# A change to a kernel

A Trainium2 kernel in Tile for eight cores. Each change is traced through the code before it is run; then its result is given, and at the end why.

## The inputs

From the reference program:

~~~python
kernel_name = 'mk_early_fusion_d1_tok_img1024_r4_fcc297'
~~~

The reference program's inputs, by name, type and shape, before any split over the cores:

~~~text
x: bfloat16 [32, 96, 96, 3]
txt: bfloat16 [32, 77, 256]
L0_tok_W: bfloat16 [256, 768]
L0_tok_b: bfloat16 [256]
L0_attn_Wq: bfloat16 [256, 256]
L0_attn_Wk: bfloat16 [256, 256]
L0_attn_Wv: bfloat16 [256, 256]
L0_attn_Wo: bfloat16 [256, 256]
L0_ffn_phi_w: bfloat16 [2048, 256]
L0_ffn_phi_b: bfloat16 [2048]
L0_ffn_expert_w: bfloat16 [64, 256, 256]
L0_ffn_expert_b: bfloat16 [64, 256]
~~~

## The kernel

This version passes the check below. Parts that the changes do not touch are left out, as marked.

~~~python
import numpy as np
import ml_dtypes
import concourse.bass as bass
import concourse.tile as tile
from concourse import mybir
BF = mybir.dt.bfloat16
F32 = mybir.dt.float32
ACTF = mybir.ActivationFunctionType
ALU = mybir.AluOpType
AX = mybir.AxisListType
GROUPS = [list(range(8))]
CORES = ("core_a", "core_b", "hbm")
NB = 4
T = 113
NP = 36
C = 256
NH = 16
DH = 16
# ... lines 19 to 24 stand in the diff
        "txt": (CORES, None, None),
        "L0_ffn_expert_w": (CORES, None, None),
        "L0_ffn_expert_b": (CORES, None),
    }
def _constants():
    bf = ml_dtypes.bfloat16
    ident = np.eye(128, dtype=np.float32)
    rot = np.zeros((128, 128), np.float32)
# ... lines 33 to 35 left out
    sel = (np.arange(128)[:, None] % 32 == np.arange(128)[None, :] % 32).astype(np.float32)
    inv = 1.0 / 10000.0 ** (np.arange(0, DH, 2, dtype=np.float32) / DH)
    freqs = np.arange(T, dtype=np.float32)[:, None] * inv[None, :]
    cos = np.repeat(np.cos(freqs), 2, axis=1).T
# ... lines 40 to 59 stand in the diff
    def run(self):
        ops, by = self.ops, self.by
        users = {o["name"]: [] for o in ops}
        for o in ops:
# ... lines 64 to 74 stand in the diff
                banks += g[1]
                gives.remove(g)
            picked = None
            nxt = []
# ... lines 79 to 95 stand in the diff
                t = min(n for n in nxt if n > t + 1e-9)
# ... lines 97 to 112 stand in the diff
    out = outs[0]
    x, txt = ins["x"], ins["txt"]
# ... lines 115 to 123 stand in the diff
        wk = es.enter_context(tc.sbuf_pool(name="wk", bufs=4))
        wb = es.enter_context(tc.sbuf_pool(name="wb", bufs=2))
        pb = es.enter_context(tc.psum_pool(name="pb", bufs=8))
        def gb():
            return pb.tile([128, 512], F32, name="ps", tag="b")
        def gp(shape, dt=F32):
            return pb.tile(shape, dt, name="ps", tag="b")
# ... lines 131 to 137 stand in the diff
        wraw = sb("wraw", [128, 4, 2, 256])
# ... lines 139 to 286 stand in the diff
        CT = sb("CT", [128, NB, 16, T])
        xsE = phr[:].rearrange("p t d -> p (t d)").rearrange("p (j u d) -> p j u d", j=8, u=2)
        xgE = ph2[:].rearrange("p t d -> p (t d)")[:, 0:4096].rearrange("p (j f) -> p j f", j=8)
        xs = [sb("xs%d" % u, [128, 8, 256]) for u in range(2)]
        xg = [sb("xg%d" % u, [128, 8, 256]) for u in range(2)]
        XT = sb("XT", [128, 2, 2, 128])
        xc = sb("xc", [128, 2, 256], F32)
        mv3 = sb("mv3", [128, 2, 2], F32)
        rs3 = sb("rs3", [128, 2], F32)
        xt = sb("xt", [128, 2, 256])
        ys = sb("ys", [128, 2, 256])
# ... lines 298 to 310 stand in the diff
                    for r in (r0, r0 + 1):
                        R["A", b, r] = gb()
                    for mp in range(4):
                        for r in (r0, r0 + 1):
                            nc.tensor.matmul(
                                R["A", b, r][0:T, mp * T:(mp + 1) * T],
                                qm[r * 32:(r + 1) * 32, mp // 2, mp % 2, b, :], kT[r * 32:(r + 1) * 32, mp // 2, b, :], start=True, stop=True)
                return fn
            def Am(r):
                def fn(e):
                    nc.vector.tensor_reduce(
# ... lines 322 to 330 stand in the diff
                for mp in range(4):
                    nc.tensor.transpose(pm[:, mp, 0:T], nmPs[b][:, mp].rearrange("p r c -> p (r c)"), ident[0:T, 0:T])
# ... lines 333 to 340 stand in the diff
                for r in range(4):
                    R["C", b, r] = gb()
                for r in range(4):
                    nc.tensor.matmul(R["C", b, r][0:T, 0:452], onesm[r * 32:(r + 1) * 32, 0:T], nmT[r * 32:(r + 1) * 32].rearrange("p m t -> p (m t)"), start=True, stop=False)
                for m in range(2):
                    for r in range(4):
                        nc.tensor.matmul(
                            R["C", b, r][0:T, m * 226:m * 226 + 226].rearrange("p (a t) -> p a t", a=2),
                            kT[r * 32:(r + 1) * 32, m, b, :], qm[r * 32:(r + 1) * 32, m, :, b, :], start=False, stop=(m == 1))
            def Cx(r):
# ... lines 351 to 359 stand in the diff
                for h in range(NH):
                    nc.tensor.matmul(po[:, h, :], R["pT", b][:, ((h % 8) // 2) * 4 + (h // 8) * 2 + h % 2, :], va[:, b, h, :], start=True, stop=True)
            def Dr(e):
                nc.vector.reciprocal(rsA[:, b, :], R["D", b][:, :, DH])
# ... lines 364 to 372 stand in the diff
                onf = R["on", b][:].rearrange("p h d -> p (h d)")
                for k in range(2):
                    nc.tensor.transpose(ps[:, k, 0:T], onf[:, k * 128:(k + 1) * 128], ident[0:T, 0:T])
# ... lines 376 to 383 stand in the diff
                for k in range(2):
                    nc.tensor.matmul(ps[:], R["oT", b][:, k, :], wT[:, k, 5, :], start=(k == 0), stop=(k == 1))
            def Fh(e):
                nc.vector.tensor_tensor(h2[:, b, :], R["F", b][:], hbf[:, b, :], ALU.add)
            def Fs(e):
                R["st", b] = wk.tile([T, 6], F32, name="st2")
                R["mv", b] = wk.tile([T, 2], F32, name="mv2")
                nc.vector.bn_stats(R["st", b][:], h2[:, b, :])
                nc.vector.bn_aggr(R["mv", b][:], R["st", b][:])
            def Fl(e):
                R["rs", b] = wk.tile([T, 1], F32, name="rs2")
                nc.scalar.activation(R["rs", b][:], R["mv", b][:, 1:2], ACTF.Ln, bias=epsc[0:T, :])
# ... lines 396 to 406 stand in the diff
                for k in range(2):
# ... lines 408 to 415 stand in the diff
                    R["H", b, u] = ps
                    for k in range(2):
                        nc.tensor.matmul(ps[0:T, :], x2T[:, k, b, :], phT[:, k, u * 512:(u + 1) * 512], start=(k == 0), stop=(k == 1))
                return fn
            def He(u):
                def fn(e):
                    if u == 0:
                        R["Ee", b] = wb.tile([T, 8, PS, 8], BF, name="E")
                    nc.scalar.activation(
                        R["Ee", b][:, u * 2:(u + 1) * 2].rearrange("p j s n -> p j n s"),
# ... lines 426 to 433 stand in the diff
                        R["t1", b] = wb.tile([T, 8, 16, 8], BF, name="t1")
                    E = R["Ee", b]
                    eng = nc.gpsimd if e == "POOL" else nc.vector
                    eng.tensor_tensor(R["t1", b][:, h * 4:h * 4 + 4], E[:, h * 4:h * 4 + 4, 0:16], E[:, h * 4:h * 4 + 4, 16:32], ALU.add)
                return fn
# ... lines 439 to 449 left out
                with nc.allow_low_precision("bf16 softmax weights"):
                    nc.vector.reciprocal(R["rb", b][:].rearrange("p j n -> p (j n)"), t4[:].rearrange("p j n -> p (j n)"))
            def ID(e):
# ... lines 453 to 462 stand in the diff
                    ps = gb()
                    R["J", b, g] = ps
                    for q in range(4):
                        t = g * 4 + q
                        for k in range(2):
                            nc.tensor.matmul(ps[:, q * T:(q + 1) * T], phT[:, k, t * 128:(t + 1) * 128], x2T[:, k, b, :], start=(k == 0), stop=(k == 1))
                return fn
            def Je(g):
                def fn(e):
                    nc.scalar.activation(CT[:, b, g * 4:g * 4 + 4, :].rearrange("p g t -> p (g t)"), R["J", b, g][:, 0:452], ACTF.Exp)
                return fn
# ... lines 474 to 478 left out
            def Jl(e):
                lnC = wk.tile([128, T], F32, name="lnC")
                nc.scalar.activation(lnC[:], R["pc", b][:], ACTF.Ln)
                R["rcb", b] = wk.tile([128, T], BF, name="rcb")
                nc.scalar.activation(R["rcb", b][:], lnC[:], ACTF.Exp, scale=-1.0)
# ... lines 484 to 494 stand in the diff
                R[key, u, j2] = ps
                for jj in range(2):
# ... lines 497 to 504 stand in the diff
            for j2 in range(4):
                xtilde("XE", (0, 1, 2), u, j2, xsE[:, j2 * 2:j2 * 2 + 2, u, :], 0.9)
        for b in range(NB):
            slots(b)
# ... lines 509 to 524 stand in the diff
                nc.tensor.matmul(R["px"][:], ident, xgE[:, r, :], start=(r == 0), stop=False)
        def RL(u):
            def fn(e):
# ... lines 528 to 536 stand in the diff
                st = wk.tile([128, 6], F32, name="st3")
                nc.vector.bn_stats(st[:], xc[:, u, :])
# ... lines 539 to 546 stand in the diff
            return fn
        def Ot(e):
            nc.scalar.activation(xt[:].rearrange("p u d -> p (u d)"), xc[:].rearrange("p u d -> p (u d)"), ACTF.Tanh)
        def Op(e):
            ps = gp([128, 2, 2, 128], BF)
            R["O"] = ps
# ... lines 553 to 566 stand in the diff
                R["P", a] = ps
                for k in range(3):
                    for nl in range(4):
# ... lines 570 to 573 left out
                            nc.tensor.matmul(o, lhs, ewt[:, n, k, :], start=(k == 0), stop=False, tile_position=(0, nl * 32))
                        else:
# ... lines 576 to 590 stand in the diff
                    R["M", b] = gp([T, 256])
                for j in range(8):
                    nc.tensor.matmul(R["M", b][:], CT[:, b, 2 * j + a, :], yg[:, a, j, :], start=(a == 0 and j == 0), stop=(a == 1 and j == 7))
# ... lines 594 to 602 stand in the diff
            incs = [cc.remote_dma_broadcast_einops(og[:, b], ob[:, b], remote_sem=cc.sems[b], repeat="R p f -> S p R f") for b in range(NB)]
            for b in range(NB):
                cc.wait_inc(cc.sems[b], incs[b], acquire=[og[:, b]])
        for b in range(NB):
            nc.sync.dma_start(out.rearrange("(r b) t c -> b t r c", b=NB)[b], og[:, b])
~~~

## The check

Each version is built for the chip and then run in the instruction-level simulator with its race detector on. The run must end, and the outputs must be finite and agree with the reference within bounds. A version can fail by a data race, a semaphore race, a deadlock, NaN or inf, wrong values, a read of memory that it has not written, or a refusal by the build. The simulator fills memory that was never written with NaN and refuses most reads of bytes that still belong to an earlier tile. Tile gives a tile its slot at its first write; tiles of one tag take their slots in the order in which the code first writes them, while other ready work may be reordered; a deadlock over slots is found when the kernel is built.

## Change 1, to the kernel above

~~~diff
--- before.py
+++ after.py
@@ -19,6 +19,7 @@
 NE = 64
 PS = 32
 NS = NE * PS
+SKEW = 3.0
 def input_shard_spec():
     return {
         "x": (CORES, None, None, None),
@@ -40,20 +41,21 @@
     sin = np.repeat(np.sin(freqs), 2, axis=1).T
     cos = np.tile(cos, (8, 1))
     sin = np.tile(sin, (8, 1))
-    mats = np.concatenate([ident, rot, sel, cos, sin], axis=1).astype(bf)
     mask = np.zeros((128, 2), np.float32)
     mask[:, 0] = (np.arange(128) // 16) % 2 == 0
     mask[:, 1] = (np.arange(128) // 16) % 2 == 1
-    return mats, mask
+    return np.concatenate([ident, rot, sel, cos, sin, mask], axis=1).astype(bf)
 class Plan:
     LAT = 0.2
-    def __init__(self, banks):
+    def __init__(self, banks, filler, fill_cost):
         self.ops = []
         self.by = {}
         self.banks = banks
-    def op(self, name, eng, cost, fn, deps=(), take=0, give=0, bias=0.0):
-        o = dict(name=name, eng=eng if isinstance(eng, tuple) else (eng,), cost=cost, fn=fn, deps=[d for d in deps if d],
-                 take=take, give=give, bias=bias, idx=len(self.ops))
+        self.filler = filler
+        self.fill_cost = fill_cost
+    def op(self, name, eng, fn, deps=(), take=0, give=0, bias=0.0):
+        o = dict(name=name, eng=eng, fn=fn, deps=[d for d in deps if d], take=take, give=give, bias=bias, idx=len(self.ops))
+        assert name not in self.by, name
         self.ops.append(o)
         self.by[name] = o
         return name
@@ -64,11 +66,13 @@
             for d in o["deps"]:
                 users[d].append(o)
         rank = {}
-        for o in reversed(ops):
-            rank[o["name"]] = o["cost"] + max([self.LAT + rank[u["name"]] for u in users[o["name"]]], default=0.0)
+        def ranked(o):
+            n = o["name"]
+            if n not in rank:
+                rank[n] = min(o["eng"].values()) + max([self.LAT + ranked(u) for u in users[n]], default=0.0)
+            return rank[n]
         free, done, banks, t = {}, {}, self.banks, 0.0
-        left = list(ops)
-        left.sort(key=lambda o: (-(rank[o["name"]] + o["bias"]), o["idx"]))
+        left = sorted(ops, key=lambda o: (-(ranked(o) + o["bias"]), o["idx"]))
         gives, order = [], []
         while left:
             for g in [g for g in gives if g[0] <= t + 1e-9]:
@@ -79,17 +83,19 @@
             for o in left:
                 if any(d not in done for d in o["deps"]):
                     continue
-                ready = max([done[d][0] + (0.0 if done[d][1] in o["eng"] else self.LAT) for d in o["deps"]], default=0.0)
-                engs = [e for e in o["eng"] if e == "NET" or free.get(e, 0.0) <= t + 1e-9]
-                if ready > t + 1e-9:
-                    nxt.append(ready)
+                best = None
+                for e, c in o["eng"].items():
+                    ready = max([done[d][0] + (0.06 if done[d][1] == e else self.LAT) for d in o["deps"]], default=0.0)
+                    if e != "NET":
+                        ready = max(ready, free.get(e, 0.0))
+                    if best is None or ready + c < best[0]:
+                        best = (ready + c, ready, e)
+                if best[1] > t + 1e-9:
+                    nxt.append(best[1])
                     continue
-                if not engs:
-                    nxt.append(min(free[e] for e in o["eng"]))
+                if o["take"] > banks + 1e-9:
                     continue
-                if o["take"] > banks:
-                    continue
-                picked = (o, engs[0])
+                picked = (o, best[2])
                 break
             if picked is None:
                 nxt += [g[0] for g in gives]
@@ -97,16 +103,23 @@
                 continue
             o, e = picked
             left.remove(o)
-            cost = o["cost"]
-            done[o["name"]] = (t + cost, e)
+            end = t + o["eng"][e]
+            done[o["name"]] = (end, e)
+            if e == "PE":
+                n = int((t - free.get(e, 0.0) - 0.1) / self.fill_cost)
+                order += [(None, e)] * max(n, 0)
             if e != "NET":
-                free[e] = t + cost
+                free[e] = end
             banks -= o["take"]
             if o["give"]:
-                gives.append((t + cost + self.LAT, o["give"]))
+                gives.append((end + self.LAT, o["give"]))
             order.append((o, e))
         for o, e in order:
-            o["fn"](e)
+            if o is None:
+                self.filler()
+            else:
+                o["fn"](e)
+        self.times = {k: v[0] for k, v in done.items()}
         return max(d[0] for d in done.values())
 def kernel(tc, ins, outs):
     nc = tc.nc
@@ -115,9 +128,7 @@
     tokw, tokb = ins["L0_tok_W"], ins["L0_tok_b"]
     phi_w, phi_b = ins["L0_ffn_phi_w"], ins["L0_ffn_phi_b"]
     ew, eb = ins["L0_ffn_expert_w"], ins["L0_ffn_expert_b"]
-    mats_np, mask_np = _constants()
-    mats_d = nc.inline_tensor(mats_np, name="mats")
-    mask_d = nc.inline_tensor(mask_np, name="maskt")
+    mats_d = nc.inline_tensor(_constants(), name="mats")
     import contextlib
     with contextlib.ExitStack() as es:
         wp = es.enter_context(tc.sbuf_pool(name="wts", bufs=1))
@@ -131,7 +142,7 @@
         nc.scalar.preload_act_table_set("natural_log_exp_and_others")
         def sb(name, shape, dt=BF):
             return wp.tile(shape, dt, name=name)
-        mats = sb("mats", [128, 3 * 128 + 2 * T])
+        mats = sb("mats", [128, 3 * 128 + 2 * T + 2])
         mask = sb("mask", [128, 2], F32)
         xr = sb("xr", [96, 2, 576])
         tw = sb("tw", [128, 2, 768])
@@ -139,148 +150,242 @@
         hbf = sb("hbf", [T, NB, C])
         tb = sb("tb", [1, C])
         phr = sb("phr", [128, 16, 256])
-        pbt = sb("pbt", [128, 16])
+        pbr = sb("pbr", [16, 128])
         ewt = sb("ewt", [128, 8, 2, 256])
         ebr = sb("ebr", [1, 8, 256])
-        nc.scalar.dma_start(mats[:], mats_d[:, :])
         nc.sync.dma_start(xr[:], x.rearrange("(t b) (n q l) w c -> (b n q) t (l w c)", t=2, n=6, q=8))
-        nc.scalar.dma_start(tw[:], tokw.rearrange("(o p) k -> p o k", p=128))
+        nc.sync.dma_start(mats[:], mats_d[:, :])
+        nc.sync.dma_start(tw[:], tokw.rearrange("(o p) k -> p o k", p=128))
         nc.gpsimd.dma_start(hbf[NP:T, :, :], txt.rearrange("b t c -> t b c"))
         nc.gpsimd.dma_start(tb[:], tokb.rearrange("(o c) -> o c", o=1))
         for i, nm in enumerate(["Wq", "Wk", "Wv", "Wo"]):
             nc.sync.dma_start(wraw[:, i], ins["L0_attn_" + nm].rearrange("(o p) k -> p o k", p=128))
         nc.sync.dma_start(phr[:], phi_w.rearrange("(t p) d -> p t d", p=128))
-        nc.gpsimd.dma_start(mask[:], mask_d[:, :])
-        with nc.allow_non_contiguous_dma(reason="small bias"):
-            nc.gpsimd.dma_start(pbt[:], phi_b.rearrange("(t p) -> p t", p=128))
+        nc.gpsimd.dma_start(pbr[:], phi_b.rearrange("(t p) -> t p", p=128))
         nc.sync.dma_start(ewt[:], ew.rearrange("n (k p) h -> p n k h", p=128))
         nc.gpsimd.dma_start(ebr[:], eb.rearrange("(o n) h -> o n h", o=1))
         ident = mats[:, 0:128]
         sel = mats[:, 256:384]
         cos = mats[:, 384:384 + T]
         sin = mats[:, 384 + T:384 + 2 * T]
+        zt = sb("zt", [128, 256])
+        nc.vector.memset(zt[:], 0.0)
         ones = sb("ones", [1, 128])
         nc.vector.memset(ones[:], 1.0)
         epsc = sb("epsc", [128, 1], F32)
         nc.vector.memset(epsc[:], 1e-5)
-        evac_i = [0]
-        def evac(o, i):
-            evac_i[0] += 1
-            if evac_i[0] % 2:
+        nhalf = sb("nhalf", [128, 1], F32)
+        nc.vector.memset(nhalf[:], -0.5)
+        xT = sb("xT", [96, 2, 8, 128])
+        nc.vector.memset(xT[:, :, :, 36:64], 0.0)
+        onesm = sb("onesm", [128, T])
+        nc.vector.memset(onesm[:], 1.0)
+        x2 = sb("x2", [T, NB, C + 1])
+        nc.vector.memset(x2[:, :, C:C + 1], 1.0)
+        va = sb("va", [T, NB, NH, DH + 1])
+        nc.gpsimd.memset(va[:, :, :, DH:DH + 1], 1.0)
+        nmPs = [sb("nmP%d" % i, [T, 4, 4, 32]) for i in range(4)]
+        for i in range(4):
+            nc.gpsimd.memset(nmPs[i][:], 0.0)
+        warm = gp([128, 256])
+        R = {}
+        P = Plan(7, lambda: nc.tensor.matmul(warm[:], zt[:, 0:128], zt[:], start=True, stop=True), 0.22)
+        nop = lambda e: None
+        def copier(e, o, i):
+            if e == "DVE":
                 nc.vector.tensor_copy(o, i)
             else:
                 nc.scalar.copy(o, i)
+        for nm, t in (("xr", 2.55), ("mats", 3.0), ("tw", 4.3), ("txt", 4.8), ("w0", 5.2), ("w1", 5.6), ("w2", 6.0), ("w3", 6.4), ("phr", 9.7), ("ew", 13.2)):
+            P.op(nm, {"NET": t}, nop)
         twT = sb("twT", [96, 8, 256])
+        xs2 = sb("xs2", [96, 2, 6, 96])
+        def f_tw(half):
+            def fn(e):
+                ps = gp([96, 4, 256], BF)
+                R["tw", half] = ps
+                for q in range(4):
+                    for o in range(2):
+                        k0 = (half * 4 + q) * 96
+                        nc.tensor.transpose(ps[:, q, o * 128:(o + 1) * 128], tw[:, o, k0:k0 + 96], ident)
+            return fn
+        def f_twe(half):
+            return lambda e: copier(e, twT[:, half * 4:half * 4 + 4, :], R["tw", half][:])
+        def f_xs(t):
+            return lambda e: nc.vector.tensor_copy(xs2[:, t].rearrange("p n (l k) -> p l n k", l=2), xr[:, t].rearrange("p (l n k) -> p l n k", l=2, n=6))
+        def f_xt(t):
+            def fn(e):
+                ps = gp([96, 6, 96], BF)
+                R["xt", t] = ps
+                for n2 in range(6):
+                    nc.tensor.transpose(ps[:, n2, :], xs2[:, t, n2], ident[0:96, 0:96])
+            return fn
+        def f_xte(t, b):
+            def fn(e):
+                dst = xT[:, t, :, b * 64:b * 64 + 36].rearrange("p q (n m) -> p n m q", m=6)
+                src = R["xt", t][:].rearrange("p m (b n q) -> p b n m q", b=2, n=6)[:, b]
+                copier(e, dst, src)
+            return fn
+        def f_emb(t):
+            def fn(e):
+                ps = gp([128, 256])
+                R["emb", t] = ps
+                nc.tensor.matmul(ps[0:100, :], ones[0:1, 0:100], tb[:], start=True, stop=False)
+                for q in range(8):
+                    nc.tensor.matmul(ps[0:100, :], xT[:, t, q, 0:100], twT[:, q, :], start=False, stop=(q == 7))
+            return fn
+        def f_embe(t, b):
+            return lambda e: copier(e, hbf[0:NP, 2 * t + b, :], R["emb", t][b * 64:b * 64 + 36, :])
+        for t in range(2):
+            P.op(("xs", t), {"DVE": 0.22}, f_xs(t), ["xr"])
+            P.op(("xt", t), {"PE": 0.3}, f_xt(t), [("xs", t), "mats"], take=1)
+            for b in range(2):
+                P.op(("xte", t, b), {"DVE": 0.37, "ACT": 0.3}, f_xte(t, b), [("xt", t)], give=0.5)
         for half in range(2):
-            ps = gp([96, 4, 256], BF)
-            for q in range(4):
-                for o in range(2):
-                    k0 = (half * 4 + q) * 96
-                    nc.tensor.transpose(ps[:, q, o * 128:(o + 1) * 128], tw[:, o, k0:k0 + 96], ident)
-            evac(twT[:, half * 4:half * 4 + 4, :], ps[:])
-        xs2 = sb("xs2", [96, 2, 6, 96])
+            P.op(("tw", half), {"PE": 0.47}, f_tw(half), ["tw", "mats"], take=1)
+            P.op(("twe", half), {"DVE": 0.6, "ACT": 0.9}, f_twe(half), [("tw", half)], give=1)
         for t in range(2):
-            nc.vector.tensor_copy(xs2[:, t].rearrange("p n (l k) -> p l n k", l=2), xr[:, t].rearrange("p (l n k) -> p l n k", l=2, n=6))
-        xT = sb("xT", [96, 2, 8, 128])
-        nc.gpsimd.memset(xT[:], 0.0)
-        for t in range(2):
-            ps = gp([96, 6, 96], BF)
-            for n2 in range(6):
-                nc.tensor.transpose(ps[:, n2, :], xs2[:, t, n2], ident[0:96, 0:96])
+            P.op(("emb", t), {"PE": 1.1}, f_emb(t), [("twe", 0), ("twe", 1), ("xte", t, 0), ("xte", t, 1), "txt"], take=1)
             for b in range(2):
-                dst = xT[:, t, :, b * 64:b * 64 + 36].rearrange("p q (n m) -> p n m q", m=6)
-                src = ps[:].rearrange("p m (b n q) -> p b n m q", b=2, n=6)[:, b]
-                evac(dst, src)
-        pe_ps = gp([128, 2, 256])
-        for t in range(2):
-            for q in range(8):
-                nc.tensor.matmul(pe_ps[0:100, t, :], xT[:, t, q, 0:100], twT[:, q, :], start=(q == 0), stop=False)
-            nc.tensor.matmul(pe_ps[0:100, t, :], ones[0:1, 0:100], tb[:], start=False, stop=True)
-        hv = hbf[0:NP].rearrange("p (t b) c -> p t b c", b=2)
-        evac(hv[:, :, 0, :], pe_ps[0:36])
-        evac(hv[:, :, 1, :], pe_ps[64:100])
+                P.op(("embe", t, b), {"DVE": 0.33, "ACT": 0.27}, f_embe(t, b), [("emb", t)], give=0.5)
         wT = sb("wT", [128, 2, 6, 256])
+        def f_wr(wi, ih):
+            def fn(e):
+                ps = gp([128, 2, 256])
+                R["wr", wi, ih] = ps
+                for oh in range(2):
+                    nc.tensor.matmul(ps[:, oh, :], wraw[:, wi, oh, ih * 128:(ih + 1) * 128], mats[:, 0:256], start=True, stop=True)
+            return fn
+        def f_wre(wi, ih):
+            return lambda e: copier(e, wT[:, ih, 2 * wi:2 * wi + 2, :].rearrange("p r (o c) -> p o r c", o=2), R["wr", wi, ih][:].rearrange("p o (r c) -> p o r c", r=2))
+        def f_wt(wi):
+            def fn(e):
+                ps = gp([128, 2, 256], BF)
+                R["wt", wi] = ps
+                for ih in range(2):
+                    for oh in range(2):
+                        nc.tensor.transpose(ps[:, ih, oh * 128:(oh + 1) * 128], wraw[:, wi, oh, ih * 128:(ih + 1) * 128], ident)
+            return fn
+        def f_wte(wi):
+            return lambda e: copier(e, wT[:, :, 2 + wi, :], R["wt", wi][:])
         for wi in range(2):
             for ih in range(2):
-                ps = gp([128, 2, 256])
-                for oh in range(2):
-                    nc.tensor.matmul(ps[:, oh, :], wraw[:, wi, oh, ih * 128:(ih + 1) * 128], mats[:, 0:256], start=True, stop=True)
-                evac(wT[:, ih, 2 * wi:2 * wi + 2, :].rearrange("p r (o c) -> p o r c", o=2), ps[:].rearrange("p o (r c) -> p o r c", r=2))
+                P.op(("wr", wi, ih), {"PE": 0.27}, f_wr(wi, ih), ["w%d" % wi], take=1)
+                P.op(("wre", wi, ih), {"DVE": 0.6, "ACT": 0.48}, f_wre(wi, ih), [("wr", wi, ih)], give=1)
         for wi in range(2, 4):
-            ps = gp([128, 2, 256], BF)
-            for ih in range(2):
-                for oh in range(2):
-                    nc.tensor.transpose(ps[:, ih, oh * 128:(oh + 1) * 128], wraw[:, wi, oh, ih * 128:(ih + 1) * 128], ident)
-            evac(wT[:, :, 2 + wi, :], ps[:])
-        def layernorm(src, dst, nm):
-            st = wk.tile([T, 6], F32, name="st" + nm)
-            mv = wk.tile([T, 2], F32, name="mv" + nm)
-            rs = wk.tile([T, 1], F32, name="rs" + nm)
-            nc.vector.bn_stats(st[:], src)
-            nc.vector.bn_aggr(mv[:], st[:])
-            nc.scalar.activation(rs[:], mv[:, 1:2], ACTF.Ln, bias=epsc[0:T, :])
-            nc.scalar.activation(rs[:], rs[:], ACTF.Exp, scale=-0.5)
-            nc.vector.tensor_scalar(dst, src, mv[:, 0:1], rs[:], ALU.subtract, ALU.mult)
+            P.op(("wt", wi), {"PE": 0.25}, f_wt(wi), ["w%d" % wi], take=1)
+            P.op(("wte", wi), {"DVE": 0.33, "ACT": 0.48}, f_wte(wi), [("wt", wi)], give=1)
         xln = sb("xln", [T, NB, C])
         xlT = sb("xlT", [128, 2, NB, T])
+        def norm1(b):
+            def s(e):
+                R["st1", b] = wk.tile([T, 6], F32, name="st1")
+                R["mv1", b] = wk.tile([T, 2], F32, name="mv1")
+                nc.vector.bn_stats(R["st1", b][:], hbf[:, b, :])
+                nc.vector.bn_aggr(R["mv1", b][:], R["st1", b][:])
+            def l(e):
+                R["rs1", b] = wk.tile([T, 1], F32, name="rs1")
+                nc.scalar.activation(R["rs1", b][:], R["mv1", b][:, 1:2], ACTF.Ln, bias=epsc[0:T, :])
+                nc.scalar.activation(R["rs1", b][:], R["rs1", b][:], ACTF.Exp, scale=-0.5)
+            def n(e):
+                nc.vector.tensor_scalar(xln[:, b, :], hbf[:, b, :], R["mv1", b][:, 0:1], R["rs1", b][:], ALU.subtract, ALU.mult)
+            def tp(e):
+                ps = gp([128, 2, T + 1], BF)
+                R["lt", b] = ps
+                for k in range(2):
+                    nc.tensor.transpose(ps[:, k, 0:T], xln[:, b, k * 128:(k + 1) * 128], ident[0:T, 0:T])
+            P.op(("ls", b), {"DVE": 0.54}, s, [("embe", b // 2, b % 2), "txt"])
+            P.op(("ll", b), {"ACT": 0.42}, l, [("ls", b)])
+            P.op(("ln", b), {"DVE": 0.26}, n, [("ll", b)])
+            P.op(("lt", b), {"PE": 0.13}, tp, [("ln", b)], take=1)
+            P.op(("lte", b), {"DVE": 0.27, "ACT": 0.24}, lambda e: copier(e, xlT[:, :, b, :], R["lt", b][:, :, 0:T]), [("lt", b)], give=1)
         for b in range(NB):
-            layernorm(hbf[:, b, :], xln[:, b, :], "1")
-            ps = gp([128, 2, T + 1], BF)
-            for k in range(2):
-                nc.tensor.transpose(ps[:, k, 0:T], xln[:, b, k * 128:(k + 1) * 128], ident[0:T, 0:T])
-            nc.scalar.copy(xlT[:, :, b, :], ps[:, :, 0:T])
+            norm1(b)
         qm = sb("qm", [128, 2, 2, NB, T])
         kT = sb("kT", [128, 2, NB, T])
         cosb = cos.unsqueeze(1).broadcast_to([128, NB, T])
         sinb = sin.unsqueeze(1).broadcast_to([128, NB, T])
+        P.op("mask", {"DVE": 0.1}, lambda e: nc.vector.tensor_copy(mask[:], mats[:, 384 + 2 * T:386 + 2 * T]), ["mats"])
+        def qk(m, wi):
+            def mm(rr):
+                def fn(e):
+                    pq = gb()
+                    R["qk", m, wi, rr] = pq
+                    for k in range(2):
+                        nc.tensor.matmul(pq[:, 0:452], wT[:, k, 2 * wi + rr, m * 128:(m + 1) * 128], xlT[:, k].rearrange("p b t -> p (b t)"), start=(k == 0), stop=(k == 1))
+                return fn
+            def rt(e):
+                R["rt", m, wi] = wb.tile([128, NB, T], BF, name="rt")
+                nc.scalar.copy(R["rt", m, wi][:].rearrange("p b t -> p (b t)"), R["qk", m, wi, 1][:, 0:452])
+            def ta(e):
+                R["ta", m, wi] = wb.tile([128, NB, T], BF, name="ta")
+                nc.vector.tensor_tensor(R["ta", m, wi][:], R["qk", m, wi, 0][:, 0:452].rearrange("p (b t) -> p b t", b=NB), cosb, ALU.mult)
+            def tb2(e):
+                R["tb2", m, wi] = wb.tile([128, NB, T], BF, name="tb2")
+                nc.vector.tensor_tensor(R["tb2", m, wi][:], R["rt", m, wi][:], sinb, ALU.mult)
+            def add(e):
+                if wi == 0:
+                    R["tq", m] = wb.tile([128, NB, T], BF, name="tq")
+                nc.vector.tensor_tensor(kT[:, m] if wi else R["tq", m][:], R["ta", m, wi][:], R["tb2", m, wi][:], ALU.add)
+            def msk(par):
+                def fn(e):
+                    if e == "ACT":
+                        nc.scalar.mul(qm[:, m, par], R["tq", m][:], mask[:, par:par + 1])
+                    else:
+                        nc.vector.tensor_scalar(qm[:, m, par], R["tq", m][:], mask[:, par:par + 1], None, ALU.mult)
+                return fn
+            for rr in range(2):
+                P.op(("qk", m, wi, rr), {"PE": 0.48}, mm(rr), [("wre", wi, 0), ("wre", wi, 1)] + [("lte", b) for b in range(NB)], take=1)
+            P.op(("rt", m, wi), {"ACT": 0.43}, rt, [("qk", m, wi, 1)], give=1)
+            P.op(("ta", m, wi), {"DVE": 0.54}, ta, [("qk", m, wi, 0)], give=1)
+            P.op(("tb2", m, wi), {"DVE": 0.3}, tb2, [("rt", m, wi)])
+            P.op(("add", m, wi), {"DVE": 0.3}, add, [("ta", m, wi), ("tb2", m, wi)])
+            if wi == 0:
+                for par in range(2):
+                    P.op(("qm", m, par), {"DVE": 0.25}, msk(par), [("add", m, wi), "mask"])
         for m in range(2):
             for wi in range(2):
-                pqs = []
-                for rr in range(2):
-                    pq = gb()
-                    pqs.append(pq)
-                    for k in range(2):
-                        nc.tensor.matmul(pq[:, 0:452], wT[:, k, 2 * wi + rr, m * 128:(m + 1) * 128], xlT[:, k].rearrange("p b t -> p (b t)"), start=(k == 0), stop=(k == 1))
-                ta = wb.tile([128, NB, T], BF, name="ta")
-                tb2 = wb.tile([128, NB, T], BF, name="tb2")
-                rt = wb.tile([128, NB, T], BF, name="rt")
-                nc.scalar.copy(rt[:].rearrange("p b t -> p (b t)"), pqs[1][:, 0:452])
-                nc.vector.tensor_tensor(ta[:], pqs[0][:, 0:452].rearrange("p (b t) -> p b t", b=NB), cosb, ALU.mult)
-                nc.vector.tensor_tensor(tb2[:], rt[:], sinb, ALU.mult)
-                if wi == 1:
-                    nc.vector.tensor_tensor(kT[:, m], ta[:], tb2[:], ALU.add)
-                else:
-                    tq = wb.tile([128, NB, T], BF, name="tq")
-                    nc.vector.tensor_tensor(tq[:], ta[:], tb2[:], ALU.add)
-                    for par in range(2):
-                        nc.vector.tensor_scalar(qm[:, m, par], tq[:], mask[:, par:par + 1], None, ALU.mult)
-        va = sb("va", [T, NB, NH, DH + 1])
-        nc.gpsimd.memset(va[:], 1.0)
+                qk(m, wi)
+        def vmm(b):
+            def fn(e):
+                ps = gp([T, 256])
+                R["v", b] = ps
+                for k in range(2):
+                    nc.tensor.matmul(ps[:], xlT[:, k, b, :], wT[:, k, 4, :], start=(k == 0), stop=(k == 1))
+            return fn
+        def vev(b):
+            return lambda e: copier(e, va[:, b, :, 0:DH], R["v", b][:].rearrange("p (h d) -> p h d", h=NH))
         for b in range(NB):
-            ps = gp([T, 256])
-            for k in range(2):
-                nc.tensor.matmul(ps[:], xlT[:, k, b, :], wT[:, k, 4, :], start=(k == 0), stop=(k == 1))
-            nc.scalar.copy(va[:, b, :, 0:DH], ps[:].rearrange("p (h d) -> p h d", h=NH))
+            P.op(("v", b), {"PE": 0.25}, vmm(b), [("lte", b), ("wte", 2)], take=1)
+            P.op(("ve", b), {"ACT": 0.27, "DVE": 0.34}, vev(b), [("v", b)], give=1)
         ph2 = sb("ph2", [128, 16, 257])
+        phT = sb("phT", [128, 2, NS])
+        def f_pbe(e):
+            nc.vector.tensor_copy(ph2[:, :, 256], R["pb"][:])
+        def f_pb(e):
+            R["pb"] = gp([128, 16], BF)
+            nc.tensor.transpose(R["pb"][:], pbr[:], ident[0:16, 0:16])
+        def f_ph(t):
+            sl = slice(t * 8, t * 8 + 8)
+            return lambda e: nc.gpsimd.tensor_tensor(ph2[:, sl, 0:256], phr[:, sl, :], phr[:, sl, 128:129].broadcast_to([128, 8, 256]), ALU.subtract)
+        P.op("pb", {"PE": 0.1}, f_pb, ["phr"], take=1)
+        P.op("pbe", {"DVE": 0.1}, f_pbe, ["pb"], give=1)
         for t in range(2):
-            sl = slice(t * 8, t * 8 + 8)
-            nc.gpsimd.tensor_tensor(ph2[:, sl, 0:256], phr[:, sl, :], phr[:, sl, 128:129].broadcast_to([128, 8, 256]), ALU.subtract)
-        nc.gpsimd.tensor_copy(ph2[:, :, 256], pbt[:])
-        phT = sb("phT", [128, 2, NS])
+            P.op(("ph", t), {"POOL": 3.6}, f_ph(t), ["phr"])
+        def f_pt(k, g):
+            def fn(e):
+                ps = gp([128, 1024], BF)
+                R["pt", k, g] = ps
+                for t in range(8):
+                    nc.tensor.transpose(ps[:, t * 128:(t + 1) * 128], ph2[:, g * 8 + t, k * 129:k * 129 + 128], ident)
+            return fn
+        def f_pte(k, g):
+            return lambda e: copier(e, phT[:, k, g * 1024:(g + 1) * 1024], R["pt", k, g][:])
         for k in range(2):
             for g in range(2):
-                ps = gp([128, 1024], BF)
-                for t in range(8):
-                    nc.tensor.transpose(ps[:, t * 128:(t + 1) * 128], ph2[:, g * 8 + t, k * 129:k * 129 + 128], ident)
-                evac(phT[:, k, g * 1024:(g + 1) * 1024], ps[:])
-        onesm = sb("onesm", [128, T])
-        nc.vector.memset(onesm[:], 1.0)
-        nmPs = [sb("nmP%d" % i, [T, 4, 4, 32]) for i in range(4)]
-        for i in range(4):
-            nc.gpsimd.memset(nmPs[i][:], 0.0)
+                P.op(("pt", k, g), {"PE": 0.5}, f_pt(k, g), [("ph", g), "pbe"], take=1)
+                P.op(("pte", k, g), {"DVE": 0.6, "ACT": 0.9}, f_pte(k, g), [("pt", k, g)], give=1)
         h2 = sb("h2", [T, NB, C], F32)
-        x2 = sb("x2", [T, NB, C + 1])
-        nc.gpsimd.memset(x2[:, :, C:C + 1], 1.0)
         x2T = sb("x2T", [128, 2, NB, T])
         D = sb("D", [T, NB, 8, PS, 8])
         rsA = sb("rsA", [T, NB, NH], F32)
@@ -298,13 +403,6 @@
         yg = sb("yg", [128, 2, 8, 256])
         ob = sb("ob", [T, NB, C])
         og = D[:].rearrange("p b j s n -> p (b j s n)").rearrange("p (b r c) -> p b r c", r=8, b=NB)
-        R = {}
-        P = Plan(8)
-        def copier(e, o, i):
-            if e == "DVE":
-                nc.vector.tensor_copy(o, i)
-            else:
-                nc.scalar.copy(o, i)
         def batch(b):
             def A(r0):
                 def fn(e):
@@ -322,9 +420,9 @@
                         nmPs[b][:, :, r, 0], R["A", b, r][0:T, 0:452].rearrange("p (m t) -> p m t", m=4), AX.X, ALU.max, negate=True)
                 return fn
             for r0 in (0, 2):
-                P.op(("A", b, r0), "PE", 0.45, A(r0), take=2)
+                P.op(("A", b, r0), {"PE": 0.25}, A(r0), [("add", m, 1) for m in range(2)] + [("qm", m, par) for m in range(2) for par in range(2)], take=2, bias=SKEW * (NB - b))
                 for r in (r0, r0 + 1):
-                    P.op(("Am", b, r), "DVE", 0.54, Am(r), [("A", b, r0)], give=1)
+                    P.op(("Am", b, r), {"DVE": 0.54}, Am(r), [("A", b, r0)], give=1, bias=SKEW * (NB - b))
             def Bp(e):
                 pm = gp([128, 4, T + 1], BF)
                 R["B", b] = pm
@@ -333,8 +431,8 @@
             def Bc(e):
                 R["nmT", b] = wk.tile([128, 4, T], BF, name="nmT")
                 nc.scalar.copy(R["nmT", b][:], R["B", b][:, :, 0:T])
-            P.op(("Bp", b), "PE", 0.35, Bp, [("Am", b, r) for r in range(4)], take=1)
-            P.op(("Bc", b), "ACT", 0.43, Bc, [("Bp", b)], give=1)
+            P.op(("Bp", b), {"PE": 0.35}, Bp, [("Am", b, r) for r in range(4)], take=1, bias=SKEW * (NB - b))
+            P.op(("Bc", b), {"ACT": 0.43}, Bc, [("Bp", b)], give=1, bias=SKEW * (NB - b))
             def Cp(e):
                 nmT = R["nmT", b]
                 R["pT", b] = wb.tile([T, NH, T], BF, name="pT")
@@ -351,9 +449,9 @@
                 def fn(e):
                     nc.scalar.activation(R["pT", b][:, r * 4:r * 4 + 4, :].rearrange("p h t -> p (h t)"), R["C", b, r][0:T, 0:452], ACTF.Exp, scale=0.25)
                 return fn
-            P.op(("C", b), "PE", 0.9, Cp, [("Bc", b)], take=4)
+            P.op(("C", b), {"PE": 0.9}, Cp, [("Bc", b)], take=4, bias=SKEW * (NB - b))
             for r in range(4):
-                P.op(("Cx", b, r), "ACT", 0.43, Cx(r), [("C", b), ("D", b - 2) if b >= 2 else None], give=1)
+                P.op(("Cx", b, r), {"ACT": 0.43}, Cx(r), [("C", b), ("D", b - 2) if b >= 2 else None], give=1, bias=SKEW * (NB - b))
             def Dp(e):
                 po = gp([T, NH, DH + 1])
                 R["D", b] = po
@@ -364,9 +462,9 @@
             def Do(e):
                 R["on", b] = wk.tile([T, NH, DH], BF, name="on")
                 nc.vector.tensor_tensor(R["on", b][:], R["D", b][:, :, 0:DH], rsA[:, b, :].unsqueeze(2).broadcast_to([T, NH, DH]), ALU.mult)
-            P.op(("D", b), "PE", 1.4, Dp, [("Cx", b, r) for r in range(4)], take=1)
-            P.op(("Dr", b), "DVE", 0.17, Dr, [("D", b)])
-            P.op(("Do", b), "DVE", 0.34, Do, [("Dr", b)], give=1)
+            P.op(("D", b), {"PE": 1.4}, Dp, [("Cx", b, r) for r in range(4)] + [("ve", b)], take=1, bias=SKEW * (NB - b))
+            P.op(("Dr", b), {"DVE": 0.17}, Dr, [("D", b)], bias=SKEW * (NB - b))
+            P.op(("Do", b), {"DVE": 0.34}, Do, [("Dr", b)], give=1, bias=SKEW * (NB - b))
             def Ep(e):
                 ps = gp([128, 2, T + 1], BF)
                 R["E", b] = ps
@@ -376,8 +474,8 @@
             def Ec(e):
                 R["oT", b] = wk.tile([128, 2, T], BF, name="oT")
                 nc.scalar.copy(R["oT", b][:], R["E", b][:, :, 0:T])
-            P.op(("Ep", b), "PE", 0.2, Ep, [("Do", b)], take=1)
-            P.op(("Ec", b), "ACT", 0.24, Ec, [("Ep", b)], give=1)
+            P.op(("Ep", b), {"PE": 0.2}, Ep, [("Do", b)], take=1, bias=SKEW * (NB - b))
+            P.op(("Ec", b), {"ACT": 0.24}, Ec, [("Ep", b)], give=1, bias=SKEW * (NB - b))
             def Fp(e):
                 ps = gp([T, 256])
                 R["F", b] = ps
@@ -396,11 +494,11 @@
                 nc.scalar.activation(R["rs", b][:], R["rs", b][:], ACTF.Exp, scale=-0.5)
             def Fx(e):
                 nc.vector.tensor_scalar(x2[:, b, 0:C], h2[:, b, :], R["mv", b][:, 0:1], R["rs", b][:], ALU.subtract, ALU.mult)
-            P.op(("Fp", b), "PE", 0.3, Fp, [("Ec", b)], take=1)
-            P.op(("Fh", b), "DVE", 0.34, Fh, [("Fp", b)], give=1)
-            P.op(("Fs", b), "DVE", 0.41, Fs, [("Fh", b)])
-            P.op(("Fl", b), "ACT", 0.42, Fl, [("Fs", b)])
-            P.op(("Fx", b), "DVE", 0.32, Fx, [("Fl", b)])
+            P.op(("Fp", b), {"PE": 0.3}, Fp, [("Ec", b), ("wte", 3)], take=1, bias=SKEW * (NB - b))
+            P.op(("Fh", b), {"DVE": 0.34}, Fh, [("Fp", b)], give=1, bias=SKEW * (NB - b))
+            P.op(("Fs", b), {"DVE": 0.41}, Fs, [("Fh", b)], bias=SKEW * (NB - b))
+            P.op(("Fl", b), {"ACT": 0.42}, Fl, [("Fs", b)], bias=SKEW * (NB - b))
+            P.op(("Fx", b), {"DVE": 0.32}, Fx, [("Fl", b)], bias=SKEW * (NB - b))
             def Gp(e):
                 ps = gp([128, 2, T + 1], BF)
                 R["G", b] = ps
@@ -408,8 +506,8 @@
                     nc.tensor.transpose(ps[:, k, 0:T], x2[:, b, k * 129:k * 129 + 128], ident[0:T, 0:T])
             def Gc(e):
                 nc.scalar.copy(x2T[:, :, b, :], R["G", b][:, :, 0:T])
-            P.op(("Gp", b), "PE", 0.2, Gp, [("Fx", b)], take=1)
-            P.op(("Gc", b), "ACT", 0.24, Gc, [("Gp", b)], give=1)
+            P.op(("Gp", b), {"PE": 0.2}, Gp, [("Fx", b)], take=1, bias=SKEW * (NB - b))
+            P.op(("Gc", b), {"ACT": 0.24}, Gc, [("Gp", b)], give=1, bias=SKEW * (NB - b))
             def H(u):
                 def fn(e):
                     ps = gb()
@@ -426,8 +524,8 @@
                         R["H", b, u][0:T].rearrange("p (j n s) -> p j n s", s=PS, j=2), ACTF.Exp)
                 return fn
             for u in range(4):
-                P.op(("H", b, u), "PE", 0.65, H(u), [("Gc", b)], take=1)
-                P.op(("He", b, u), "ACT", 0.48, He(u), [("H", b, u), ("He", b, u - 1) if u else None, ("ID", b - 2) if b >= 2 else None], give=1)
+                P.op(("H", b, u), {"PE": 0.65}, H(u), [("Gc", b), ("pte", 0, u // 2), ("pte", 1, u // 2)], take=1, bias=SKEW * (NB - b))
+                P.op(("He", b, u), {"ACT": 0.48}, He(u), [("H", b, u), ("He", b, u - 1) if u else None, ("ID", b - 2) if b >= 2 else None], give=1, bias=SKEW * (NB - b))
             def It1(h):
                 def fn(e):
                     if h == 0:
@@ -453,10 +551,10 @@
                 nc.vector.tensor_tensor(D[:, b], R["Ee", b][:], R["rb", b][:].unsqueeze(2).broadcast_to([T, 8, PS, 8]), ALU.mult)
             on_dve = b == NB - 1
             for h in range(2):
-                P.op(("It1", b, h), "DVE" if on_dve else "POOL", 0.33 if on_dve else 1.15, It1(h), [("He", b, 2 * h + 1), ("It1", b, 0) if h else None])
-            P.op(("It2", b), "DVE", 0.54, It2, [("It1", b, 0), ("It1", b, 1)])
-            P.op(("It4", b), "DVE", 0.82, It4, [("It2", b)])
-            P.op(("ID", b), "DVE", 1.14, ID, [("It4", b)])
+                P.op(("It1", b, h), {"DVE": 0.34} if on_dve else {"POOL": 1.15}, It1(h), [("He", b, 2 * h + 1), ("It1", b, 0) if h else None], bias=SKEW * (NB - b))
+            P.op(("It2", b), {"DVE": 0.54}, It2, [("It1", b, 0), ("It1", b, 1)], bias=SKEW * (NB - b))
+            P.op(("It4", b), {"DVE": 0.82}, It4, [("It2", b)], bias=SKEW * (NB - b))
+            P.op(("ID", b), {"DVE": 1.14}, ID, [("It4", b)], bias=SKEW * (NB - b))
         def slots(b):
             def J(g):
                 def fn(e):
@@ -484,11 +582,11 @@
             def Jm(e):
                 nc.vector.tensor_tensor(CT[:, b], CT[:, b], R["rcb", b][:].unsqueeze(1).broadcast_to([128, 16, T]), ALU.mult)
             for g in range(4):
-                P.op(("J", b, g), "PE", 0.6, J(g), [("Gc", b)], take=1)
-                P.op(("Je", b, g), "ACT", 0.43, Je(g), [("J", b, g)], give=1)
-            P.op(("Js", b), "PE", 1.2, Js, [("Je", b, g) for g in range(4)], take=1)
-            P.op(("Jl", b), "ACT", 0.4, Jl, [("Js", b)], give=1)
-            P.op(("Jm", b), "DVE", 1.0, Jm, [("Jl", b)])
+                P.op(("J", b, g), {"PE": 0.6}, J(g), [("Gc", b), ("pte", 0, g // 2), ("pte", 1, g // 2)], take=1)
+                P.op(("Je", b, g), {"ACT": 0.43}, Je(g), [("J", b, g)], give=1)
+            P.op(("Js", b), {"PE": 1.2}, Js, [("Je", b, g) for g in range(4)], take=1)
+            P.op(("Jl", b), {"ACT": 0.4}, Jl, [("Js", b)], give=1)
+            P.op(("Jm", b), {"DVE": 1.0}, Jm, [("Jl", b)])
         def xtilde(key, bs, u, j2, dst, cost):
             def mm(e):
                 ps = gp([128, 2, 256])
@@ -497,8 +595,8 @@
                     j = j2 * 2 + jj
                     for b in bs:
                         nc.tensor.matmul(ps[:, jj, :], D[:, b, j, u * 16:(u + 1) * 16].rearrange("p s n -> p (s n)"), x2[:, b, 0:C], start=(b == bs[0]), stop=(b == bs[-1]))
-            P.op((key, u, j2), "PE", cost, mm, [("ID", b) for b in bs], take=1)
-            P.op((key + "e", u, j2), ("ACT", "DVE"), 0.55, lambda e: copier(e, dst, R[key, u, j2][:]), [(key, u, j2)], give=1)
+            P.op((key, u, j2), {"PE": cost}, mm, [("ID", b) for b in bs], take=1)
+            P.op((key + "e", u, j2), {"ACT": 0.48, "DVE": 0.6}, lambda e: copier(e, dst, R[key, u, j2][:]), [(key, u, j2)], give=1)
         for b in range(NB):
             batch(b)
         for u in range(2):
@@ -509,16 +607,15 @@
         for u in range(2):
             for j2 in range(4):
                 xtilde("XL", (3,), u, j2, xs[u][:, j2 * 2:j2 * 2 + 2, :], 0.3)
-        def a2a(e):
-            with tc.collective(replica_groups=GROUPS, shared_outs=[xgE, xg[0][:], xg[1][:]], sems=3) as cc:
-                pieces = [(xgE, xsE.rearrange("p j u d -> p j (u d)")), (xg[0][:], xs[0][:]), (xg[1][:], xs[1][:])]
+        def exchange(pieces, stream):
+            with tc.collective(replica_groups=GROUPS, shared_outs=[o for o, i in pieces], sems=len(pieces), stream=stream) as cc:
                 incs = [cc.remote_dma_broadcast_einops(o, i, remote_sem=sem, rearrange="R p S f -> S p R f") for (o, i), sem in zip(pieces, cc.sems)]
                 for (o, i), sem, inc in zip(pieces, cc.sems, incs):
                     cc.wait_inc(sem, inc, acquire=[o])
-        nop = lambda e: None
-        P.op("netE", "NET", 5.0, nop, [("XEe", u, j) for u in range(2) for j in range(4)])
-        P.op("net0", "NET", 3.0, nop, [("XLe", 0, j) for j in range(4)] + ["netE"])
-        P.op("net1", "NET", 3.0, a2a, [("XLe", 1, j) for j in range(4)] + ["net0"])
+        P.op("netE", {"NET": 4.5}, lambda e: exchange([(xgE, xsE.rearrange("p j u d -> p j (u d)"))], None), [("XEe", u, j) for u in range(2) for j in range(4)])
+        P.op("netL", {"NET": 0.0}, lambda e: exchange([(xg[u][:], xs[u][:]) for u in range(2)], "late"), [("XLe", u, j) for u in range(2) for j in range(4)] + ["netE"])
+        P.op("net0", {"NET": 2.9}, nop, [("XLe", 0, j) for j in range(4)])
+        P.op("net1", {"NET": 2.9}, nop, [("XLe", 1, j) for j in range(4)])
         def RE(e):
             R["px"] = gb()
             for r in range(8):
@@ -528,9 +625,9 @@
                 for r in range(8):
                     nc.tensor.matmul(R["px"][:, u * 256:(u + 1) * 256], ident, xg[u][:, r, :], start=False, stop=(u == 1 and r == 7))
             return fn
-        P.op("RE", "PE", 2.1, RE, ["netE", "net1"], take=1)
-        P.op("RL0", "PE", 1.1, RL(0), ["RE", "net0"])
-        P.op("RL1", "PE", 1.1, RL(1), ["RL0", "net1"])
+        P.op("RE", {"PE": 2.1}, RE, ["netE"], take=1)
+        P.op("RL0", {"PE": 1.1}, RL(0), ["RE", "net0", "netL"])
+        P.op("RL1", {"PE": 1.1}, RL(1), ["RL0", "net1", "netL"])
         def Oc(u):
             def fn(e):
                 nc.vector.tensor_scalar(xc[:, u, :], R["px"][:, u * 256:(u + 1) * 256], -33000.0, 65000.0, ALU.max, ALU.min)
@@ -539,8 +636,8 @@
                 nc.vector.bn_aggr(mv3[:, u, :], st[:])
             return fn
         def Ol(e):
-            nc.scalar.activation(rs3[:], mv3[:, :, 1], ACTF.Ln, bias=epsc[:])
-            nc.scalar.activation(rs3[:], rs3[:], ACTF.Exp, scale=-0.5)
+            nc.gpsimd.tensor_tensor(rs3[:], mv3[:, :, 1], epsc[:].broadcast_to([128, 2]), ALU.add)
+            nc.gpsimd.tensor_tensor(rs3[:], rs3[:], nhalf[:].broadcast_to([128, 2]), ALU.pow)
         def On(u):
             def fn(e):
                 nc.vector.tensor_scalar(xc[:, u, :], xc[:, u, :], mv3[:, u, 0:1], rs3[:, u:u + 1], ALU.subtract, ALU.mult)
@@ -553,14 +650,15 @@
             for u in range(2):
                 for k in range(2):
                     nc.tensor.transpose(ps[:, k, u, :], xt[:, u, k * 128:(k + 1) * 128], ident)
-        P.op("Oc0", "DVE", 0.75, Oc(0), ["RL0", "RL1"])
-        P.op("Oc1", "DVE", 0.75, Oc(1), ["RL1"], give=1)
-        P.op("Ol", "ACT", 0.42, Ol, ["Oc0", "Oc1"])
-        P.op("On0", "DVE", 0.33, On(0), ["Ol"])
-        P.op("On1", "DVE", 0.33, On(1), ["Ol"])
-        P.op("Ot", "ACT", 1.8, Ot, ["On0", "On1"] + [("Jl", b) for b in range(NB)])
-        P.op("Op", "PE", 0.45, Op, ["Ot"], take=1)
-        P.op("Ox", "DVE", 0.34, lambda e: nc.vector.tensor_copy(XT[:], R["O"][:]), ["Op"], give=1)
+        P.op("Oc0", {"DVE": 0.75}, Oc(0), ["RL0", "RL1"])
+        P.op("Oc1", {"DVE": 0.75}, Oc(1), ["RL1"], give=1)
+        P.op("Ol", {"POOL": 0.75}, Ol, ["Oc0", "Oc1"])
+        P.op("On0", {"DVE": 0.33}, On(0), ["Ol"])
+        P.op("On1", {"DVE": 0.33}, On(1), ["Ol"])
+        P.op("tab", {"ACT": 1.3}, lambda e: nc.scalar.preload_act_table_set("exp_and_others"), [("Jl", b) for b in range(NB)])
+        P.op("Ot", {"ACT": 0.55}, Ot, ["On0", "On1", "tab"])
+        P.op("Op", {"PE": 0.45}, Op, ["Ot"], take=1)
+        P.op("Ox", {"DVE": 0.34}, lambda e: nc.vector.tensor_copy(XT[:], R["O"][:]), ["Op"], give=1)
         def Pe(a):
             def fn(e):
                 ps = gp([128, 256])
@@ -576,15 +674,16 @@
                             nc.tensor.matmul(o, ones[0:1, 0:32], ebr[:, n, :], start=False, stop=True, tile_position=(0, nl * 32))
             return fn
         for a in range(2):
-            P.op(("P", a), "PE", 0.8, Pe(a), ["Ox"], take=1)
-            P.op(("ys", a), "ACT" if a == 0 else "DVE", 0.35, (lambda a: lambda e: copier(e, ys[:, a, :], R["P", a][:]))(a), [("P", a)], give=1)
+            P.op(("P", a), {"PE": 0.8}, Pe(a), ["Ox"], take=1)
+            P.op(("ys", a), {"ACT": 0.27} if a == 0 else {"DVE": 0.34}, (lambda a: lambda e: copier(e, ys[:, a, :], R["P", a][:]))(a), [("P", a)], give=1)
         def gather(e):
             with tc.collective(replica_groups=GROUPS, shared_outs=[yg[:]], sems=2) as cc:
                 incs = [cc.remote_dma_broadcast_einops(yg[:, a], ys[:, a], remote_sem=cc.sems[a], repeat="R p f -> S p R f") for a in range(2)]
                 for a in range(2):
                     cc.wait_inc(cc.sems[a], incs[a], acquire=[yg[:, a]])
-        P.op(("ag", 0), "NET", 3.0, nop, [("ys", 0)])
-        P.op(("ag", 1), "NET", 3.0, gather, [("ys", 1), ("ag", 0)])
+        P.op("agE", {"NET": 0.0}, gather, [("ys", 0), ("ys", 1)])
+        P.op(("ag", 0), {"NET": 2.8}, nop, [("ys", 0)])
+        P.op(("ag", 1), {"NET": 2.8}, nop, [("ys", 1)])
         def M(a, b):
             def fn(e):
                 if a == 0:
@@ -594,9 +693,9 @@
             return fn
         for a in range(2):
             for b in range(NB):
-                P.op(("M", a, b), "PE", 1.0, M(a, b), [("ag", a), ("ag", 1), ("Jm", b), ("M", 0, b) if a else None], take=1 - a, bias=NB - b)
+                P.op(("M", a, b), {"PE": 1.0}, M(a, b), ["agE", ("ag", a), ("Jm", b), ("M", 0, b) if a else None], take=1 - a, bias=NB - b)
                 if a:
-                    P.op(("Mo", b), "DVE", 0.34, (lambda b: lambda e: nc.vector.tensor_tensor(ob[:, b, :], R["M", b][:], h2[:, b, :], ALU.add))(b), [("M", 1, b)], give=1)
+                    P.op(("Mo", b), {"DVE": 0.34}, (lambda b: lambda e: nc.vector.tensor_tensor(ob[:, b, :], R["M", b][:], h2[:, b, :], ALU.add))(b), [("M", 1, b)], give=1)
         with tc.manual_schedule(engines={mybir.EngineType.PE, mybir.EngineType.Activation, mybir.EngineType.DVE}):
             P.run()
         with tc.collective(replica_groups=GROUPS, shared_outs=[og], sems=NB) as cc:
~~~

### Trace

1. The diff in order.
 - The host constants merge the mask into `mats`.
 - `Plan` gains per-engine costs, the PE `filler`, 7 banks, recursive rank and `SKEW` bias.
 - Loads move queue, and `pbr` replaces `pbt`.
 - `zt`, `nhalf` and `warm` are new.
 - Embedding, weight transposes, LN1, rope, V and phi become plan operations using tag `b` of `pb`, `wk` (4 slots) and `wb` (2 slots).
 - `exchange` becomes two collectives, one with `stream="late"`.
 - `Ol` moves to GpSimd with `ALU.pow`.
 - `tab` preloads a table set.
 - The gather is emitted at `agE`.

2. Do the banks still fit? `warm` is one tile of tag `b`, and `Plan(7...)` leaves seven of the eight slots. The halves, `give=0.5` in `xte` and `embe`, can sum to one bank across two different tiles. Then a PE write waits for the other half's reader. That reader depends only on an earlier `xt` or `emb`, already ahead of it on PE, so this costs time only.

3. Are the new sources written first? `mask` comes from `mats[:, 384 + 2 * T:386 + 2 * T]`. The width is 3·128+2·113+2 = 612, and those are columns 610 to 611. `pbr` [16,128] is transposed with `ident[0:16, 0:16]` into a bf16 [128,16] tile and copied to `ph2[:, :, 256]`. `xT` is zeroed in columns 36:64, and `emb` reads 0:100, with 0:36 and 64:100 filled by `xte`. `va` gets ones in its last column and the rest from `ve`. Each is covered.

4. Does the table change lose a function? `tab` depends on every `Jl`, the last Ln user. Afterwards ACT has Tanh and copies; the Trainium skill, "ScalarE: Activation LUTs", puts tanh in `exp_and_others`. `Ol` computes (var+eps)^-0.5 with both operands in SBUF, legal memory for GpSimd; the Trainium skill does not say whether GpSimd takes pow.

5. The rope block used to be traced under Tile's own ordering. Its operations now run inside `manual_schedule` for PE, ACT and DVE, in the order from `Plan.run`. The tiles `ta` and `tb2` come from `wb` with `bufs=2`, while four (m, wi) pairs each make one. A `ta` tile is freed by its reader `add`, also on DVE. Could the plan put a `ta` write before the `add` that frees its slot? The deps of `ta` are only `[("qk", m, wi, 0)]`; nothing names an earlier `add`. The banks are counted, but the `wb` slots are not.

6. Ranks decide. With a the rank of `A`, `qm` is a+0.45. `add` is a+0.95 for wi=0 and a+0.50 for wi=1. `tb2` is a+1.45 and a+1.00. `ta` is a+1.69 and a+1.24. `rt` is a+2.08 and a+1.63. The `qk` with rr=1 is a+2.76 and a+2.31; with rr=0 it is a+2.37 and a+1.92. These operations have no bias. A waiting wi=1 `ta` therefore always outranks a waiting wi=0 `add`.

7. PE order, from time 0 when all `lte` are visible, at 0.48 each: (0,0,rr1) ends 0.48, (1,0,rr1) 0.96, (0,0,rr0) 1.44, (1,0,rr0) 1.92, (0,1,rr1) 2.40, (1,1,rr1) 2.88, (0,1,rr0) 3.36, (1,1,rr0) 3.84. `v` and `pt` rank lower and do not interpose while a `qk` is ready. Bank returns at 1.31, 1.79 and 2.38 keep this within seven.

8. DVE, with LAT 0.2 across engines and 0.06 on the same one:
 - `rt(0,0)` ends 1.11, so `tb2(0,0)` runs 1.31 to 1.61.
 - `ta(0,0)` is ready 1.64 and runs to 2.18.
 - `ta(1,0)` was ready at 2.12 and outranks `tb2(1,0)`; it runs to 2.72.
 - `tb2(1,0)` runs to 3.02.
 - `add(0,0)` runs to 3.32, freeing the first `ta` slot.
 - `rt(0,1)` ended 3.03, so `tb2(0,1)` is ready 3.23. Its a+1.00 beats `add(1,0)` at a+0.95, and it runs to 3.62.
 - `ta(0,1)`, ready 3.56, a+1.24, runs to 4.16 in the freed slot.
 - At 4.16 `ta(1,1)`, ready 4.04, a+1.24, is picked again ahead of `add(1,0)`.

9. Slots of tag `ta` at that point: `ta(1,0)`, unread by `add(1,0)`, and `ta(0,1)`, unread by `add(0,1)`. Both adds come later on DVE in the fixed order. The fourth `ta` write waits for one of them, and each waits behind that write on the same in-order queue. That is a cycle over slots.

10. How firm is the order? The tightest choice is at 3.62, 0.06 after `ta(0,1)` becomes ready. Extra DVE work such as `pbe` or a `ve` delays DVE and leaves `add(1,0)` further behind. If `tb2(0,0)` is late because ACT is busy, `ta(0,0)` still starts at 1.64, both `tb2` follow, then `tb2(0,1)` and `ta(0,1)`; the third `ta` then meets two unread tiles, an earlier cycle. Only an ACT operation delaying `rt(0,1)` near 2.60 would let `add(1,0)` in. `v(3)` runs after the `qk` group, so its `ve` is too late, and `ph(0)` ends only at 13.3, so `pte` is unlikely to be there. An earlier `ve` sitting exactly there is possible but not indicated.

11. The remaining places. `rt` has two slots as well, but its writer is on ACT and its reader `tb2` on DVE; the fourth `rt` needs `tb2(1,0)`, already ahead. `tq` has only two tiles. `netL` precedes `RL0` and `RL1` by dependency, and `RE` follows `netE`, so received buffers are read after their `acquire`. `agE` precedes every `M`. How the builder separates the default and `"late"` streams is not in the printed lines.

12. Weighing: the `ta` cycle follows from the printed ranks and costs and is met when the kernel is built, before any run. The pow operand and the second stream are unknowns only. The forecast is a deadlock over the two `ta` slots on DVE, with the residual doubt in the small timing margin of step 10.

Verdict before the run: it deadlocks (chance of passing: 13 in 100).

### Result

The version deadlocked.

~~~text
concourse.bass_interp.DeadlockException: Deadlock detected!
Tile ta_420 (needed by I-421, InstTensorTensor from kernel.py::322) is waiting for a slot of tag 'ta' (without tag= or offset=, a tile's tag is its name) of pool 'wb' (bufs=2); all of that tag's slots are held by ta_388, ta_409.
If the tiles on a line above must be live at the same time, raise bufs= for their tag or give some of them another tag.
Core 0, ins I-432, InstTensorTensor from kernel.py::325 deadlocked waiting for instruction I-421, InstTensorTensor from kernel.py::322 to start in instruction I-432
Core 0, ins I-444, InstTensorTensor from kernel.py::329 deadlocked waiting for instruction I-432, InstTensorTensor from kernel.py::325 to start in instruction I-444
Core 0, ins I-445, InstTensorTensor from kernel.py::329 deadlocked waiting for instruction I-444, InstTensorTensor from kernel.py::329 to start in instruction I-445
Core 0, ins I-455, InstTensorTensor from kernel.py::329 deadlocked waiting for instruction I-421, InstTensorTensor from kernel.py::322 to complete in instruction I-455
Core 0, ins I-455, InstTensorTensor from kernel.py::329 deadlocked waiting for instruction I-432, InstTensorTensor from kernel.py::325 to complete in instruction I-455
Core 0, ins I-455, InstTensorTensor from kernel.py::329 deadlocked waiting for instruction I-445, InstTensorTensor from kernel.py::329 to start in instruction I-455
Core 0, ins I-460, InstTensorScalarPtr from kernel.py::335 deadlocked waiting for instruction I-455, InstTensorTensor from kernel.py::329 to start in instruction I-460
Core 0, ins I-461, InstTensorScalarPtr from kernel.py::335 deadlocked waiting for instruction I-460, InstTensorScalarPtr from kernel.py::335 to start in instruction I-461
Core 0, ins I-462, InstTensorScalarPtr from kernel.py::335 deadlocked waiting for instruction I-444, InstTensorTensor from kernel.py::329 to complete in instruction I-462
Core 0, ins I-462, InstTensorScalarPtr from kernels/tile_own_311084
~~~

## Trying a fix

Step 9 found it: ta_420, for I-421 at line 322, waits while ta_388 and ta_409 await their adds at line 329, later on DVE. `tb2` lacks the same dependency on `add`, and `rt` lacks one on `tb2`. Per-`m` dependencies supply all three orders without extra slots.

~~~diff
--- before.py
+++ after.py
@@ -337,7 +337,7 @@
             for rr in range(2):
                 P.op(("qk", m, wi, rr), {"PE": 0.48}, mm(rr), [("wre", wi, 0), ("wre", wi, 1)] + [("lte", b) for b in range(NB)], take=1)
-            P.op(("rt", m, wi), {"ACT": 0.43}, rt, [("qk", m, wi, 1)], give=1)
-            P.op(("ta", m, wi), {"DVE": 0.54}, ta, [("qk", m, wi, 0)], give=1)
-            P.op(("tb2", m, wi), {"DVE": 0.3}, tb2, [("rt", m, wi)])
+            P.op(("rt", m, wi), {"ACT": 0.43}, rt, [("qk", m, wi, 1), ("tb2", m, 0) if wi else None], give=1)
+            P.op(("ta", m, wi), {"DVE": 0.54}, ta, [("qk", m, wi, 0), ("add", m, 0) if wi else None], give=1)
+            P.op(("tb2", m, wi), {"DVE": 0.3}, tb2, [("rt", m, wi), ("add", m, 0) if wi else None])
             P.op(("add", m, wi), {"DVE": 0.3}, add, [("ta", m, wi), ("tb2", m, wi)])
             if wi == 0:
~~~

Each `m` now has at most one unread tile of `ta`, `tb2` and `rt`, so two slots suffice in any plan order. At most four `qk` banks can wait on the new dependencies, out of seven, and the wi=0 work can still proceed. No space is added. Other `wb` tiles already follow `D` or `ID` of b-2. The doubts left are faults hidden until now: `ALU.pow` on GpSimd, the `"late"` stream and the half-bank gives in a shifted plan. Chance of passing: 69 in 100.

The patched version passed the check.

The run confirms that the three dependencies together remove the slot wait; it tests none alone, and the `rt` one is not needed on the printed costs. It was not run on a chip. The patch cures the fault, and leaves the plan less freedom in how it orders an `m`'s wi=1 work against its wi=0 work. The forecast's "Other `wb` tiles already follow `D` or `ID` of b-2" is false for `tq`, which has only two tiles. Whether lines 439 to 449, which are left out, make further `wb` tiles cannot be read here.

## Why change 1 failed

The rule comes from the message: tiles of one tag share `bufs` slots, so in the fixed order of one engine a reader that frees a slot must come before the write that needs it. The plan counts banks, not `wb` slots. Before the change, `ta`, `tb2` and `add` were written pair by pair outside `tc.manual_schedule`, so each `add` stood before any later pair's `ta`.

On a chip. The build stops while the instructions are being ordered, so no program exists and nothing reaches a chip.

The trace in hindsight. Steps 5 to 9 decided it; their ranks and times recount. Step 10 is false at "Only an ACT operation delaying `rt(0,1)`": a PE delay of `("qk", 0, 1, 0)` beyond 0.06, or of `("qk", 0, 1, 1)` beyond 0.09, also lets `add(1,0)` in. Its "`ta(0,0)` still starts at 1.64" does not hold where `tb2(0,0)` becomes ready after 1.34 and before 1.64: `tb2(0,0)` is then running at 1.64 and pushes `ta(0,0)` back. Its 13.3 for `ph(0)` leaves out LAT: the operation is ready at 9.9 and ends at 13.5, on the plan's own clock and not on the clock of step 7. Step 11 left out a second cycle: by the trace's order `tb2(1,1)` also precedes `add(1,0)`, with `tb2(1,0)` and `tb2(0,1)` unread; the patched version orders it too. The reason step 2 gives for "costs time only" is not enough: the other half's reader must also stand, on its own engine's queue, ahead of anything that waits for that PE write. The patched run passed, which shows no such cycle in its plan. Steps 7 and 8 rest on all `lte` and weights being ready at time 0, a simplification. The pow operand and the `"late"` stream stay in the patched version, so they do not fail this check.

To carry over. When operations move into a hand-ordered schedule, list the planned order on the engine that both writes and frees a tag's tiles, and count live tiles against `bufs`. Where the writer and the reader are on different engines, check that the reader does not wait, through either queue or a data dependency, for the write that needs its slot. A planner that tracks only banks and data dependencies can place a write before the reader that frees its slot.
